# A change to a kernel

A Trainium2 kernel in raw Bass. Each change is traced through the code before it is run; then its result is given, and at the end why.

## The inputs

From the reference program:

~~~python
kernel_name = 'mk_xattn_ffn_d1_seqx_r8_81d914'
~~~

The reference program's inputs, by name, type and shape:

~~~text
x: float32 [8, 56, 128]
ctx_1024: float32 [8, 1500, 128]
mask_BxS_ik0: int32 [8, 56]
L0_xattn_Wq: float32 [128, 1024]
L0_xattn_Wkv: float32 [128, 2048]
L0_xattn_Wout: float32 [1024, 128]
L0_xattn_bout: float32 [128]
L0_ffn_w1: float32 [8, 128, 512]
L0_ffn_b1: float32 [8, 512]
L0_ffn_w2: float32 [8, 512, 128]
L0_ffn_b2: float32 [8, 128]
~~~

## The kernel

This version passes the check below.

~~~python
from contextlib import ExitStack
import concourse.bass as bass
from concourse import mybir
F32 = mybir.dt.float32
F32R = mybir.dt.float32r
I32 = mybir.dt.int32
ALU = mybir.AluOpType
ACT = mybir.ActivationFunctionType
AX = mybir.AxisListType
HEADS = 16
DIM_HEAD = 64
SCALE = DIM_HEAD ** -0.5
MASK_NEG = 1000000.0
LN_EPS = 1e-5
GELU_CUBIC = 0.044715
GELU_SLOPE = 2.0 * (2.0 / 3.141592653589793) ** 0.5
P = 128
class Batch:
    def __init__(self, i, off):
        self.i, self.off, self.parity = i, off, off % 2
    def at(self, c, k):
        if self.i is None:
            return c * self.off + k
        return self.i * (2 * c) + (c * self.off + k)
    def later(self, n):
        return Batch(self.i, self.off + n)
class Tally:
    def __init__(self, per_round, rounds):
        self.per_round, self.rounds, self.n, self.i, self.start = per_round, rounds, 0, None, 0
    def enter(self, i):
        self.i, self.start = i, self.n
    def leave(self):
        assert self.n - self.start == self.per_round, (self.n - self.start, self.per_round)
        self.i, self.n = None, self.start + self.per_round * self.rounds
    def value(self, n=None):
        n = self.n if n is None else n
        return n if self.i is None else self.i * self.per_round + n
    def add(self):
        self.n += 1
        return self.value()
def wait(eng, sem, value):
    if not isinstance(value, int) or value > 0:
        eng.wait_ge(sem, value)
def xattn_ffn(nc, x, ctx, ctx_t, mask_q, wq_t, wk_t, wv_t, w_out, b_out, w1, b1_t, w2, b2, out):
    B, N, D = x.shape
    M = ctx.shape[1]
    E, _, FF = w1.shape
    TM = 12
    MT = M // TM
    Q = HEADS * N
    QT = Q // P
    CH = Q // 2
    KM = 3
    MC = M // KM
    PAIRS = B // 2
    ROUNDS = PAIRS - 1
    FT = FF // P
    HP = HEADS // 2
    TOK = 64
    RING = 3
    assert D == P and MT * TM == M and QT * P == Q and MC * KM == M and E == B and TM % RING == 0
    MAX_AT = [(1, 1), (1, 2), (2, 0), (2, 1), (2, 2), (4, 1), (4, 2), (5, 0), (5, 1), (5, 2), (6, 0), (6, 2),
              (7, 0), (7, 1), (7, 2), (8, 1), (9, 0), (9, 1), (9, 2), (10, 0), (10, 1)]
    SUM_AT, Y_AT, ZT_AT, HID_AT, OUT_AT = (3, 0), (6, 1), (8, 0), (8, 2), (11, 2)
    SUM_DRAINED = (4, 0)
    FOLD_AT = [(3, 0), (3, 1), (3, 2), (4, 0)]
    assert len(MAX_AT) == QT * KM
    FIRST_JOBS = 4 + 1 + 2 * QT * KM + 4
    ROUND_JOBS = 2 * (QT * KM + 2) + 4
    with ExitStack() as stack:
        def sb(name, shape, dt=F32):
            return stack.enter_context(nc.sbuf_tensor(name, shape, dt))
        def sem(name):
            return stack.enter_context(nc.semaphore(name))
        ctx_raw = sb("ctx_raw", [P, TM, D])
        ctxt_raw = sb("ctxt_raw", [P, M])
        ctx_hi = sb("ctx_hi", [P, 2, TM, D], F32R)
        ctx_lo = sb("ctx_lo", [P, 2, TM, D], F32R)
        ctxt_hi = sb("ctxt_hi", [P, 2, M], F32R)
        ctxt_lo = sb("ctxt_lo", [P, 2, M], F32R)
        qk = sb("qk", [P, B, Q])
        qk_hi = sb("qk_hi", [P, 2, Q], F32R)
        qk_lo = sb("qk_lo", [P, 2, Q], F32R)
        ex = sb("ex", [P, RING, Q])
        ex_hi = sb("ex_hi", [P, RING, Q], F32R)
        ex_lo = sb("ex_lo", [P, RING, Q], F32R)
        ex_sum = sb("ex_sum", [P, 2, Q])
        shift_diag = sb("shift_diag", [P, 2, QT, P], F32R)
        chunk_max = sb("chunk_max", [P, KM, QT])
        row_max = sb("row_max", [P, 3, QT])
        att = sb("att", [P, Q])
        log_sum = sb("log_sum", [P, Q])
        inv_sum = sb("inv_sum", [P, Q])
        att_n = sb("att_n", [P, HEADS, P])
        wqk_raw = ex[:, :, :].rearrange("p r q -> p (r q)")[:, 0:2 * HP * P].rearrange("p (w j d) -> p w j d", w=2, j=HP)
        wvo_raw = att_n[:, :, :].rearrange("p (w j) d -> p w j d", w=2)
        w_qk = sb("w_qk", [P, HEADS, P])
        w_vo = sb("w_vo", [P, HEADS, P])
        w1_sb = sb("w1_sb", [P, 2, FF])
        w2_sb = sb("w2_sb", [P, 2, FT, P])
        b1_sb = sb("b1_sb", [P, E * FT])
        b2_sb = sb("b2_sb", [P, PAIRS, D])
        bout_sb = sb("bout_sb", [P, D])
        x_tok = sb("x_tok", [P, PAIRS, D])
        xn_tok = log_sum[:, 0:PAIRS * D].rearrange("p (i d) -> p i d", d=D)
        xn_t = inv_sum[:, 0:PAIRS * P].rearrange("p (i n) -> p i n", n=P)
        stats = sb("stats", [P, PAIRS, 6])
        meanvar = sb("meanvar", [P, PAIRS, 2])
        veps = sb("veps", [P, PAIRS])
        logv = sb("logv", [P, PAIRS])
        rstd0 = sb("rstd0", [P, PAIRS])
        corr = sb("corr", [P, PAIRS])
        rstd = sb("rstd", [P, PAIRS])
        mask_sb = sb("mask_sb", [P, B * QT], I32)
        negpen = sb("negpen", [P, B * QT])
        x1 = sb("x1", [P, D])
        x2 = sb("x2", [P, D])
        z = sb("z", [P, D])
        z_t = sb("z_t", [P, P])
        hid = sb("hid", [P, 2 * FT, TOK])
        hid_u = sb("hid_u", [P, 2 * FT, TOK])
        hid_e = sb("hid_e", [P, 2 * FT, TOK])
        out_sb = sb("out_sb", [P, D])
        ident = sb("ident", [P, P])
        ident8 = sb("ident8", [P, P])
        ones = sb("ones", [P, P])
        ones_r = sb("ones_r", [P, P], F32R)
        ps_s = stack.enter_context(nc.psum_tensor("ps_s", [P, 2, 2, 512], F32))
        ps_a = stack.enter_context(nc.psum_tensor("ps_a", [P, 2, 512], F32))
        ps_x = stack.enter_context(nc.psum_tensor("ps_x", [P, 2, 512], F32))
        x_in, wqk_in, wvo_in, small_in = sem("x_in"), sem("wqk_in"), sem("wvo_in"), sem("small_in")
        ctxt_in, ctx_in, ffn_in, out_stored = sem("ctxt_in"), sem("ctx_in"), sem("ffn_in"), sem("out_stored")
        x_zeroed, const_step, ident_ready, xb_ready = sem("x_zeroed"), sem("const_step"), sem("ident_ready"), sem("xb_ready")
        xn_ready, att_n_zeroed, qk_filled, qk_drained = sem("xn_ready"), sem("att_n_zeroed"), sem("qk_filled"), sem("qk_drained")
        ctxt_hi_ready, ctxt_lo_ready = sem("ctxt_hi_ready"), sem("ctxt_lo_ready")
        ctx_hi_ready, ctx_lo_ready = sem("ctx_hi_ready"), sem("ctx_lo_ready")
        qk_hi_ready, qk_lo_ready = sem("qk_hi_ready"), sem("qk_lo_ready")
        shift_ready = sem("shift_ready")
        scores_ready, ex_ready, ex_hi_ready, ex_lo_ready = sem("scores_ready"), sem("ex_ready"), sem("ex_hi_ready"), sem("ex_lo_ready")
        ex_summed, pv_done, att_ready = sem("ex_summed"), sem("pv_done"), sem("att_ready")
        job_ready, job_free = sem("job_ready"), sem("job_free")
        inv_ready, att_n_ready = sem("inv_ready"), sem("att_n_ready")
        var_ready, rstd_ready, z_ready = sem("var_ready"), sem("rstd_ready"), sem("z_ready")
        gelu_in_ready, gelu_exp_ready, gelu_ready = sem("gelu_in_ready"), sem("gelu_exp_ready"), sem("gelu_ready")
        gelu_capped, sigmoid_ready = sem("gelu_capped"), sem("sigmoid_ready")
        vec_step, act_step = sem("vec_step"), sem("act_step")
        block = stack.enter_context(nc.Block())
        def half(t):
            return t.rearrange("p (c q) -> p c q", c=2)
        def new_jobs():
            return Tally(ROUND_JOBS, ROUNDS)
        @block.sync
        def _(sp):
            sp.dma_start(wqk_raw[:, 0], wq_t).then_inc(wqk_in, 16)
            sp.dma_start(wqk_raw[:, 1], wk_t).then_inc(wqk_in, 16)
            def load_batch(b):
                n = b.at(1, 0)
                wait(sp, ctxt_lo_ready, b.at(KM, 0))
                sp.dma_start(ctxt_raw[:, :], ctx_t[bass.ds(n, 1), :, :].rearrange("a d m -> d (a m)")).then_inc(ctxt_in, 16)
                wait(sp, ctx_lo_ready, b.at(KM, 0))
                sp.dma_start(ctx_raw[0:MT, :, :], ctx[bass.ds(n, 1), :, :].rearrange("a (t p) d -> p (a t) d", t=TM)).then_inc(ctx_in, 16)
            def load_experts(i):
                sp.dma_start(w1_sb[:, :, :], w1[bass.ds(i * 2, 2), :, :].rearrange("e d f -> d e f")).then_inc(ffn_in, 16)
                for e in range(2):
                    sp.dma_start(w2_sb[:, e, :, :], w2[bass.ds(i * 2 + e, 1), :, :].rearrange("a (t p) d -> p (a t) d", p=P)).then_inc(ffn_in, 16)
            def store_pair(i, drained):
                sp.wait_ge(job_free, drained)
                for e in range(2):
                    sp.dma_start(out[bass.ds(i * 2 + e, 1), :, :].rearrange("a n d -> (a n) d"),
                                 out_sb[TOK * e:TOK * e + N, :]).then_inc(out_stored, 16)
            load_batch(Batch(None, 0))
            sp.dma_start(mask_sb[:, :], mask_q).then_inc(small_in, 16)
            sp.dma_start(b1_sb[:, :], b1_t).then_inc(small_in, 16)
            sp.dma_start(b2_sb[:, :, :], b2).then_inc(small_in, 16)
            sp.dma_start(bout_sb[:, :], b_out).then_inc(small_in, 16)
            sp.dma_start(wvo_raw[:, 0], wv_t).then_inc(wvo_in, 16)
            sp.dma_start(wvo_raw[:, 1], w_out).then_inc(wvo_in, 16)
            load_experts(0)
            load_batch(Batch(None, 1))
            load_batch(Batch(None, 2))
            with sp.Fori(0, ROUNDS - 1) as i:
                load_batch(Batch(i, 3))
                load_batch(Batch(i, 4))
                store_pair(i, i * ROUND_JOBS + FIRST_JOBS + ROUND_JOBS)
                load_experts(i + 1)
            load_batch(Batch(None, B - 1))
            store_pair(ROUNDS - 1, FIRST_JOBS + ROUNDS * ROUND_JOBS)
            load_experts(ROUNDS)
            store_pair(ROUNDS, FIRST_JOBS + ROUNDS * ROUND_JOBS + 2 + 2 + 4)
            sp.wait_ge(out_stored, 32 * PAIRS)
        @block.tensor
        def _(pe):
            jobs = new_jobs()
            def job():
                wait(pe, job_free, jobs.value(jobs.n - 1))
                bank = jobs.n % 2
                jobs.add()
                return ps_x[:, bank, :]
            def fold_job(raw, n):
                j0, r = 4 * (n // 2), n % 2
                bank = job()
                if n == 0:
                    pe.wait_ge(wqk_in if raw is wqk_raw else wvo_in, 32)
                for j in range(j0, j0 + 4):
                    mm = nc.tensor.matmul(bank[:, (j - j0) * P:(j - j0 + 1) * P],
                                          raw[64 * r:64 * r + 64, 0, j, :], raw[64 * r:64 * r + 64, 1, j, :],
                                          start=True, stop=True)
                mm.then_inc(job_ready, 1)
            def scores(b, t, between):
                u = b.parity
                wait(pe, ex_hi_ready, b.at(TM, t - 1))
                if t == 0:
                    if b.i is None and b.off == 0:
                        pe.wait_ge(qk_drained, HEADS)
                    pe.wait_ge(ctxt_lo_ready, b.at(KM, KM))
                    pe.wait_ge(qk_lo_ready, b.at(2, 2))
                rows = slice(t * MT, (t + 1) * MT)
                chunks = [slice(c * CH, (c + 1) * CH) for c in range(2)]
                dst = [ps_s[0:MT, t % 2, c, 0:CH] for c in range(2)]
                for n, (a, q) in enumerate([(ctxt_hi, qk_hi), (ctxt_hi, qk_lo), (ctxt_lo, qk_hi)]):
                    if n == 2:
                        between()
                    for c in range(2):
                        nc.tensor.matmul(dst[c], a[:, u, rows], q[:, u, chunks[c]], start=(n == 0), stop=False)
                if t == 0:
                    pe.wait_ge(shift_ready, b.at(1, 1))
                diag = shift_diag[:, u, :, :].rearrange("p t q -> p (t q)")
                for c in range(2):
                    mm = nc.tensor.matmul(dst[c], ones_r[:, 0:MT], diag[:, chunks[c]], start=False, stop=True)
                mm.then_inc(scores_ready, 1)
            def probs_ctx(b, t, between=None):
                u = b.parity
                pe.wait_ge(ex_lo_ready, b.at(TM, t + 1))
                if t == 0:
                    pe.wait_ge(ctx_lo_ready, b.at(KM, KM))
                    wait(pe, att_ready, b.at(1, 0))
                terms = [(ctx_hi, ex_hi), (ctx_hi, ex_lo), (ctx_lo, ex_hi)]
                for n, (a, e) in enumerate(terms):
                    if n == 2 and between is not None:
                        between()
                    for c in range(2):
                        mm = nc.tensor.matmul(ps_a[:, c, 0:CH], a[0:MT, u, t, :], e[0:MT, t % RING, c * CH:(c + 1) * CH],
                                              start=(t == 0 and n == 0), stop=(t == TM - 1 and n == 2))
                mm.then_inc(pv_done, 1)
            def max_job(b, k, t):
                bank = job()
                u = b.parity
                nc.tensor.matmul(bank[:, 0:MC], qk_hi[:, u, t * P:(t + 1) * P], ctxt_hi[:, u, k * MC:(k + 1) * MC],
                                 start=True, stop=True).then_inc(job_ready, 1)
            def sum_jobs(b):
                pe.wait_ge(ex_summed, b.at(TM - 1, TM - 1))
                for c in range(2):
                    nc.tensor.matmul(job()[:, 0:CH], ones[0:MT, :], ex_sum[0:MT, b.parity, c * CH:(c + 1) * CH],
                                     start=True, stop=True).then_inc(job_ready, 1)
            def y_job(pair):
                bank = job()
                pe.wait_ge(att_n_ready, pair.at(1, 4))
                for h in range(HEADS):
                    mm = nc.tensor.matmul(bank[:, 0:D], att_n[:, h, :], w_vo[:, h, :], start=(h == 0), stop=(h == HEADS - 1))
                mm.then_inc(job_ready, 1)
            zt_drained = [None]
            def zt_job(pair):
                bank = job()
                pe.wait_ge(z_ready, pair.at_pair(1))
                nc.tensor.transpose(bank[:, 0:P], z[:, :], ident[:, :]).then_inc(job_ready, 1)
                zt_drained[0] = jobs.value()
            def hidden_job(pair):
                bank = job()
                pe.wait_ge(job_free, zt_drained[0])
                pe.wait_ge(ffn_in, pair.at_pair(1, 48))
                for e in range(2):
                    for f in range(FT):
                        g = e * FT + f
                        mm = nc.tensor.matmul(bank[:, g * TOK:(g + 1) * TOK], w1_sb[:, e, f * P:(f + 1) * P],
                                              z_t[:, e * TOK:(e + 1) * TOK], start=True, stop=True)
                mm.then_inc(job_ready, 1)
            def out_job(pair):
                bank = job()
                pe.wait_ge(gelu_ready, pair.at_pair(1))
                for e in range(2):
                    for f in range(FT):
                        mm = nc.tensor.matmul(bank[e * TOK:(e + 1) * TOK, 0:D], hid[:, e * FT + f, :], w2_sb[:, e, f, :],
                                              start=(f == 0), stop=(f == FT - 1))
                mm.then_inc(job_ready, 1)
            def iteration(b, prepare=True, pair=None):
                def jobs_at(at):
                    if b.off == 0 and at in FOLD_AT:
                        fold_job(wvo_raw, FOLD_AT.index(at))
                    if b.off > 0 and at == SUM_AT:
                        sum_jobs(b.later(-1))
                    if prepare and at in MAX_AT:
                        k, t = divmod(MAX_AT.index(at), QT)
                        if t == 0:
                            pe.wait_ge(ctxt_hi_ready, b.later(1).at(KM, k + 1))
                        if (k, t) == (0, 0):
                            pe.wait_ge(qk_hi_ready, b.later(1).at(1, 0))
                        max_job(b.later(1), k, t)
                    if pair is not None:
                        for place, do in ((Y_AT, y_job), (ZT_AT, zt_job), (HID_AT, hidden_job), (OUT_AT, out_job)):
                            if at == place:
                                do(pair)
                for t in range(TM):
                    scores(b, t, lambda: jobs_at((t, 0)))
                    jobs_at((t, 1))
                    if t >= 2:
                        probs_ctx(b, t - 2, lambda: jobs_at((t, 2)))
                    elif b.off > 0:
                        probs_ctx(b.later(-1), TM - 2 + t, lambda: jobs_at((t, 2)))
                    else:
                        jobs_at((t, 2))
            for n in range(4):
                fold_job(wqk_raw, n)
            bank = job()
            pe.wait_ge(xn_ready, 1)
            pe.wait_ge(ident_ready, 1)
            for i in range(PAIRS):
                mm = nc.tensor.transpose(bank[:, i * P:(i + 1) * P], xn_tok[:, i, :], ident[:, :])
            mm.then_inc(job_ready, 1)
            pe.wait_ge(job_free, jobs.value())
            maxima = 0
            for h in range(HEADS + 1):
                if h < HEADS:
                    wait(pe, qk_drained, h - 3)
                    nc.tensor.matmul(ps_s[:, h // 2 % 2, h % 2, 0:B * N].rearrange("p (b n) -> p b n", b=B), w_qk[:, h, :],
                                     xn_t[:, :, :].rearrange("p i (e n) -> p (i e) n", e=2)[:, :, 0:N],
                                     start=True, stop=True).then_inc(qk_filled, 1)
                for _ in range(2 if h < HEADS else QT * KM):
                    t, k = divmod(maxima, KM)
                    if t < QT and (t + 1) * P <= h * N:
                        pe.wait_ge(qk_drained, -(-(t + 1) * P // N))
                        if maxima == 0:
                            pe.wait_ge(ctxt_hi_ready, KM)
                        max_job(Batch(None, 0), k, t)
                        maxima += 1
            iteration(Batch(None, 0))
            with pe.Fori(0, ROUNDS) as i:
                jobs.enter(i)
                iteration(Batch(i, 1))
                iteration(Batch(i, 2), pair=Pair(i))
            jobs.leave()
            last = Batch(None, B - 1)
            iteration(last, prepare=False)
            for t in range(TM - 2, TM):
                probs_ctx(last, t)
            sum_jobs(last)
            pair = Pair(None, ROUNDS)
            y_job(pair)
            zt_job(pair)
            hidden_job(pair)
            out_job(pair)
        @block.scalar
        def _(act):
            jobs = new_jobs()
            steps = Tally(2 * 2 + 1 + 1, ROUNDS)
            def exponentials(b, t):
                slot = t % RING
                src = ps_s[0:MT, t % 2, :, 0:CH]
                act.wait_ge(scores_ready, b.at(TM, t + 1))
                wait(act, ex_lo_ready, b.at(TM, t - RING + 1))
                wait(act, ex_summed, b.at(TM - 1, max(t - RING, 1)) if t >= RING else b.at(TM - 1, t - RING + 1))
                nc.scalar.activation(half(ex[0:MT, slot, :]), src, ACT.Exp, scale=SCALE).then_inc(ex_ready, 1)
                wait(act, pv_done, b.at(TM, t - RING + 1))
                nc.scalar.activation(half(ex_hi[0:MT, slot, :]), src, ACT.Exp, scale=SCALE).then_inc(ex_hi_ready, 1)
            def ctxt_hi_chunk(b, k):
                act.wait_ge(ctxt_in, b.at(16, 16))
                nc.scalar.copy(ctxt_hi[:, b.parity, k * MC:(k + 1) * MC], ctxt_raw[:, k * MC:(k + 1) * MC]).then_inc(ctxt_hi_ready, 1)
            def ctx_hi_chunk(b, k):
                act.wait_ge(ctx_in, b.at(16, 16))
                tiles = slice(k * TM // KM, (k + 1) * TM // KM)
                nc.scalar.copy(ctx_hi[0:MT, b.parity, tiles, :], ctx_raw[0:MT, tiles, :]).then_inc(ctx_hi_ready, 1)
            def qk_hi_part(b):
                src = qk[:, b.off, :] if b.i is None else qk[:, bass.ds(b.at(1, 0), 1), :].rearrange("p a q -> p (a q)")
                nc.scalar.copy(qk_hi[:, b.parity, :], src).then_inc(qk_hi_ready, 1)
            def att_out(b):
                act.wait_ge(pv_done, b.at(TM, TM))
                wait(act, att_n_ready, b.at(2, 0))
                nc.scalar.copy(half(att[:, :]), ps_a[:, :, 0:CH]).then_inc(att_ready, 1)
            def inverse_sums(b):
                for c in range(2):
                    n = jobs.n
                    jobs.add()
                    cols = slice(c * CH, (c + 1) * CH)
                    act.wait_ge(job_ready, jobs.value(n + 1))
                    if c == 0:
                        wait(act, att_n_ready, b.at(2, 0))
                    nc.scalar.activation(log_sum[:, cols], ps_x[:, n % 2, 0:CH], ACT.Ln).then_inc(act_step, 1)
                    act.wait_ge(act_step, steps.add())
                    nc.scalar.activation(inv_sum[:, cols], log_sum[:, cols], ACT.Exp, scale=-1.0).then_inc(inv_ready, 1)
            def inverse_std(n, value):
                act.wait_ge(var_ready, value)
                nc.scalar.activation(logv[:, 0:n], veps[:, 0:n], ACT.Ln).then_inc(act_step, 1)
                act.wait_ge(act_step, steps.add())
                nc.scalar.activation(rstd0[:, 0:n], logv[:, 0:n], ACT.Exp, scale=-0.5).then_inc(rstd_ready, 1)
            def gelu_exp(pair):
                act.wait_ge(gelu_in_ready, pair.at_pair(1))
                nc.scalar.activation(hid_e[:, :, :], hid_u[:, :, :], ACT.Exp, scale=-GELU_SLOPE).then_inc(gelu_exp_ready, 1)
            def gelu_sigmoid(pair):
                act.wait_ge(gelu_capped, pair.at_pair(1))
                nc.scalar.activation(hid_e[:, :, :], hid_u[:, :, :], ACT.Ln, bias=1.0).then_inc(act_step, 1)
                act.wait_ge(act_step, steps.add())
                nc.scalar.activation(hid_u[:, :, :], hid_e[:, :, :], ACT.Exp, scale=-1.0).then_inc(sigmoid_ready, 1)
            def iteration(b, prepare=True, pair=None):
                for t in range(TM):
                    if t == SUM_AT[0] and b.off > 0:
                        jobs.n += sum(at < SUM_AT for at in MAX_AT) if prepare else 0
                        inverse_sums(b.later(-1))
                        jobs.n += sum(at > SUM_AT for at in MAX_AT) if prepare else 0
                        jobs.n += 4 if pair is not None else 0
                    if pair is not None:
                        if t == Y_AT[0] + 1:
                            inverse_std(1, pair.at_pair(2))
                        if t == HID_AT[0] + 2:
                            gelu_exp(pair)
                        if t == HID_AT[0] + 3:
                            gelu_sigmoid(pair)
                    exponentials(b, t)
                    if prepare and t == 0:
                        qk_hi_part(b.later(1))
                    if t == 1 and b.off > 0:
                        att_out(b.later(-1))
                    if prepare and t < KM:
                        ctxt_hi_chunk(b.later(1), t)
                    if prepare and 6 <= t < 6 + KM:
                        ctx_hi_chunk(b.later(1), t - 6)
            pair_x = x.rearrange("(i e) n d -> e n i d", e=2)
            act.wait_ge(x_zeroed, 1)
            for e in range(2):
                act.dma_start(x_tok[TOK * e:TOK * e + N, :, :], pair_x[e]).then_inc(x_in, 16)
            nc.scalar.preload_act_table_set("natural_log_exp_and_others")
            inverse_std(PAIRS, 1)
            for k in range(KM):
                ctxt_hi_chunk(Batch(None, 0), k)
            for h in range(HEADS):
                act.wait_ge(qk_filled, h + 1)
                src = ps_s[:, h // 2 % 2, h % 2, 0:B * N]
                nc.scalar.copy(qk[:, :, h * N:(h + 1) * N], src.rearrange("p (b n) -> p b n", b=B))
                last = nc.scalar.copy(qk_hi[:, 0, h * N:(h + 1) * N], src[:, 0:N])
                last.then_inc(qk_drained, 1)
            for k in range(KM):
                ctx_hi_chunk(Batch(None, 0), k)
            jobs.n = FIRST_JOBS
            iteration(Batch(None, 0))
            with act.Fori(0, ROUNDS) as i:
                jobs.enter(i)
                steps.enter(i)
                iteration(Batch(i, 1))
                iteration(Batch(i, 2), pair=Pair(i))
            jobs.leave()
            steps.leave()
            last = Batch(None, B - 1)
            iteration(last, prepare=False)
            att_out(last)
            inverse_sums(last)
            pair = Pair(None, ROUNDS)
            inverse_std(1, pair.at_pair(2))
            gelu_exp(pair)
            gelu_sigmoid(pair)
        @block.vector
        def _(dve):
            jobs = new_jobs()
            steps = Tally(2 * (3 + 2) + 2 + 4 + 1, ROUNDS)
            def step(ins):
                ins.then_inc(vec_step, 1)
                dve.wait_ge(vec_step, steps.add())
            def filled():
                n = jobs.n
                dve.wait_ge(job_ready, jobs.value(n + 1))
                jobs.add()
                return ps_x[:, n % 2, :]
            def lo_part(b, t):
                slot = t % RING
                dve.wait_ge(ex_hi_ready, b.at(TM, t + 1))
                wait(dve, pv_done, b.at(TM, t - RING + 1))
                nc.vector.tensor_tensor(ex_lo[0:MT, slot, :], ex[0:MT, slot, :], ex_hi[0:MT, slot, :].bitcast(F32),
                                        ALU.subtract).then_inc(ex_lo_ready, 1)
            def max_part(k, t):
                nc.vector.tensor_reduce(chunk_max[:, k, t:t + 1], filled()[:, 0:MC], AX.X, ALU.max).then_inc(job_free, 1)
            def shifts(b):
                dve.wait_ge(job_free, jobs.value())
                step(nc.vector.tensor_reduce(row_max[:, 0, :], chunk_max[:, :, :].rearrange("p k t -> p t k"), AX.X, ALU.max))
                pen = negpen[:, b.off * QT:(b.off + 1) * QT] if b.i is None else negpen[:, bass.ds(b.at(QT, 0), QT)]
                step(nc.vector.scalar_tensor_tensor(out=row_max[:, 1, :], in0=row_max[:, 0, :], scalar=SCALE, in1=pen,
                                                    op0=ALU.mult, op1=ALU.add))
                step(nc.vector.scalar_tensor_tensor(out=row_max[:, 2, :], in0=row_max[:, 1, :], scalar=-1.0, in1=pen,
                                                    op0=ALU.mult, op1=ALU.add))
                nc.vector.tensor_tensor(shift_diag[:, b.parity, :, :],
                                        ident8[:, :].unsqueeze(1).to_broadcast([P, QT, P]),
                                        row_max[:, 2, :].unsqueeze(2).to_broadcast([P, QT, P]), ALU.mult).then_inc(shift_ready, 1)
            def normalise_att(b):
                for c in range(2):
                    bank = filled()
                    cols = slice(c * CH, (c + 1) * CH)
                    dve.wait_ge(inv_ready, b.at(2, c + 1))
                    nc.vector.tensor_tensor(log_sum[:, cols], bank[:, 0:CH], inv_sum[:, cols], ALU.mult).then_inc(job_free, 1)
                    dve.wait_ge(job_free, jobs.value())
                    step(nc.vector.scalar_tensor_tensor(out=inv_sum[:, cols], in0=log_sum[:, cols], scalar=2.0, in1=inv_sum[:, cols],
                                                        op0=ALU.subtract, op1=ALU.mult, reverse0=True))
                    if c == 0:
                        dve.wait_ge(att_ready, b.at(1, 1))
                    heads = slice(c * HP, (c + 1) * HP)
                    nc.vector.tensor_tensor(att_n[:, heads, TOK * b.parity:TOK * b.parity + N],
                                            att[:, cols].rearrange("p (h n) -> p h n", n=N),
                                            inv_sum[:, cols].rearrange("p (h n) -> p h n", n=N), ALU.mult).then_inc(att_n_ready, 1)
            def refine_rstd(n, value):
                dve.wait_ge(rstd_ready, value)
                step(nc.vector.tensor_tensor(corr[:, 0:n], veps[:, 0:n], rstd0[:, 0:n], ALU.mult))
                step(nc.vector.tensor_tensor(rstd[:, 0:n], corr[:, 0:n], rstd0[:, 0:n], ALU.mult))
                step(nc.vector.tensor_scalar(corr[:, 0:n], rstd[:, 0:n], -0.5, 1.5, ALU.mult, ALU.add))
                step(nc.vector.tensor_tensor(rstd[:, 0:n], corr[:, 0:n], rstd0[:, 0:n], ALU.mult))
            def residual(pair):
                bank = filled()
                nc.vector.tensor_tensor(x1[:, :], bank[:, 0:D], pair.pick(x_tok), ALU.add).then_inc(job_free, 1)
                dve.wait_ge(job_free, jobs.value())
                step(nc.vector.bn_stats(stats[:, 0, :], x1[:, :]))
                nc.vector.tensor_tensor(x2[:, :], x1[:, :], pair.pick(b2_sb), ALU.add)
                step(nc.vector.bn_aggr(meanvar[:, 0, :], stats[:, 0, :]))
                nc.vector.tensor_scalar(veps[:, 0:1], meanvar[:, 0, 1:2], LN_EPS, None, ALU.add).then_inc(var_ready, 1)
            def normalise(pair):
                refine_rstd(1, pair.at_pair(2))
                nc.vector.tensor_scalar(z[:, :], x1[:, :], meanvar[:, 0, 0:1], rstd[:, 0:1], ALU.subtract, ALU.mult).then_inc(z_ready, 1)
            def z_transposed():
                nc.vector.tensor_copy(z_t[:, :], filled()[:, 0:P]).then_inc(job_free, 1)
            def hidden(pair):
                bank = filled()
                n = 2 * FT
                b1 = b1_sb[:, pair.off * n:(pair.off + 1) * n] if pair.i is None else b1_sb[:, bass.ds(pair.i * n, n)]
                nc.vector.tensor_tensor(hid[:, :, :], bank.rearrange("p (g n) -> p g n", n=TOK),
                                        b1.unsqueeze(2).to_broadcast([P, n, TOK]), ALU.add).then_inc(job_free, 1)
                dve.wait_ge(job_free, jobs.value())
                step(nc.vector.scalar_tensor_tensor(out=hid_e[:, :, :], in0=hid[:, :, :], scalar=GELU_CUBIC, in1=hid[:, :, :],
                                                    op0=ALU.mult, op1=ALU.mult))
                nc.vector.scalar_tensor_tensor(out=hid_u[:, :, :], in0=hid_e[:, :, :], scalar=1.0, in1=hid[:, :, :],
                                               op0=ALU.add, op1=ALU.mult).then_inc(gelu_in_ready, 1)
            def gelu_cap(pair):
                dve.wait_ge(gelu_exp_ready, pair.at_pair(1))
                nc.vector.tensor_scalar(hid_u[:, :, :], hid_e[:, :, :], 2.0 ** 63, None, ALU.min).then_inc(gelu_capped, 1)
            def gelu(pair):
                dve.wait_ge(sigmoid_ready, pair.at_pair(1))
                nc.vector.tensor_tensor(hid[:, :, :], hid[:, :, :], hid_u[:, :, :], ALU.mult).then_inc(gelu_ready, 1)
            def output(pair):
                wait(dve, out_stored, pair.at_pair(0, 32))
                nc.vector.tensor_tensor(out_sb[:, :], filled()[:, 0:D], x2[:, :], ALU.add).then_inc(job_free, 1)
            def folded(dst, n):
                w = dst[:, :, :].rearrange("p (j r) d -> p r j d", r=2)[:, n % 2, 4 * (n // 2):4 * (n // 2) + 4, :]
                nc.vector.tensor_copy(w, filled().rearrange("p (j d) -> p j d", d=P)).then_inc(job_free, 1)
            def iteration(b, prepare=True, pair=None):
                def drain(at):
                    if b.off == 0 and at in FOLD_AT:
                        folded(w_vo, FOLD_AT.index(at))
                    if b.off > 0 and at == SUM_DRAINED:
                        normalise_att(b.later(-1))
                    if prepare and at in MAX_AT:
                        max_part(*divmod(MAX_AT.index(at), QT))
                    if pair is not None:
                        if at == Y_AT:
                            residual(pair)
                        if at == ZT_AT:
                            z_transposed()
                        if at == HID_AT:
                            hidden(pair)
                        if at == OUT_AT:
                            output(pair)
                for t in range(TM):
                    drain((t, 0))
                    if t > 0:
                        lo_part(b, t - 1)
                    elif b.off > 0:
                        lo_part(b.later(-1), TM - 1)
                    if pair is not None:
                        if t == ZT_AT[0] - 1:
                            normalise(pair)
                        if t == HID_AT[0] + 2:
                            gelu_cap(pair)
                        if t == HID_AT[0] + 3:
                            gelu(pair)
                    if prepare and t == TM - 1:
                        shifts(b.later(1))
                    drain((t, 1))
                    drain((t, 2))
            nc.vector.memset(x_tok[:, :, :], 0.0).then_inc(x_zeroed, 1)
            step(nc.vector.memset(ones[:, :], 1.0))
            step(nc.vector.tensor_copy(ones_r[:, :], ones[:, :]))
            dve.wait_ge(x_in, 32)
            for i in range(PAIRS):
                nc.vector.bn_stats(stats[:, i, :], x_tok[:, i, :]).then_inc(vec_step, 1)
                steps.add()
            dve.wait_ge(vec_step, steps.value())
            for i in range(PAIRS):
                nc.vector.bn_aggr(meanvar[:, i, :], stats[:, i, :]).then_inc(vec_step, 1)
                steps.add()
            dve.wait_ge(vec_step, steps.value())
            nc.vector.tensor_scalar(veps[:, 0:PAIRS], meanvar[:, :, 1], LN_EPS, None, ALU.add).then_inc(var_ready, 1)
            refine_rstd(PAIRS, 1)
            for i in range(PAIRS):
                nc.vector.tensor_scalar(xn_tok[:, i, :], x_tok[:, i, :], meanvar[:, i, 0:1], rstd[:, i:i + 1],
                                        ALU.subtract, ALU.mult).then_inc(vec_step, 1)
                steps.add()
            dve.wait_ge(vec_step, steps.value())
            dve.wait_ge(ident_ready, 1)
            nc.vector.tensor_scalar(ident8[:, :], ident[:, :], 1.0 / SCALE, None, ALU.mult).then_inc(xn_ready, 1)
            for n in range(4):
                folded(w_qk, n)
            nc.vector.tensor_copy(xn_t[:, :, :].rearrange("p i q -> p (i q)"), filled()).then_inc(job_free, 1)
            dve.wait_ge(small_in, 64)
            step(nc.vector.tensor_scalar(negpen[:, :], mask_sb[:, :], MASK_NEG, -MASK_NEG, ALU.mult, ALU.add))
            for i in range(PAIRS):
                ins = nc.vector.tensor_tensor(x_tok[:, i, :], x_tok[:, i, :], bout_sb[:, :], ALU.add)
                ins.then_inc(vec_step, 1)
                steps.add()
            dve.wait_ge(vec_step, steps.value())
            for t in range(QT):
                for k in range(KM):
                    max_part(k, t)
            shifts(Batch(None, 0))
            iteration(Batch(None, 0))
            dve.wait_ge(att_n_zeroed, 1)
            with dve.Fori(0, ROUNDS) as i:
                jobs.enter(i)
                steps.enter(i)
                iteration(Batch(i, 1))
                iteration(Batch(i, 2), pair=Pair(i))
            jobs.leave()
            steps.leave()
            last = Batch(None, B - 1)
            iteration(last, prepare=False)
            lo_part(last, TM - 1)
            normalise_att(last)
            pair = Pair(None, ROUNDS)
            residual(pair)
            normalise(pair)
            z_transposed()
            hidden(pair)
            gelu_cap(pair)
            gelu(pair)
            output(pair)
        @block.gpsimd
        def _(pool):
            def add_tile(b, t):
                pool.wait_ge(ex_ready, b.at(TM, t + 1))
                dst = ex_sum[0:MT, b.parity, :]
                left = ex[0:MT, 0, :] if t == 1 else dst
                if t > 1:
                    pool.wait_ge(ex_summed, b.at(TM - 1, t - 1))
                nc.gpsimd.tensor_tensor(dst, left, ex[0:MT, t % RING, :], ALU.add).then_inc(ex_summed, 1)
            def qk_lo_chunk(b, c):
                if b.i is None and b.off == 0:
                    pool.wait_ge(qk_drained, HP * (c + 1))
                else:
                    pool.wait_ge(qk_hi_ready, b.at(1, 0))
                cols = slice(c * CH, (c + 1) * CH)
                src = qk[:, b.off, cols] if b.i is None else qk[:, bass.ds(b.at(1, 0), 1), cols].rearrange("p a q -> p (a q)")
                nc.gpsimd.tensor_tensor(qk_lo[:, b.parity, cols], src, qk_hi[:, b.parity, cols].bitcast(F32),
                                        ALU.subtract).then_inc(qk_lo_ready, 1)
            def ctxt_lo_chunk(b, k):
                pool.wait_ge(ctxt_hi_ready, b.at(KM, k + 1))
                cols = slice(k * MC, (k + 1) * MC)
                nc.gpsimd.tensor_tensor(ctxt_lo[:, b.parity, cols], ctxt_raw[:, cols], ctxt_hi[:, b.parity, cols].bitcast(F32),
                                        ALU.subtract).then_inc(ctxt_lo_ready, 1)
            def ctx_lo_chunk(b, k):
                pool.wait_ge(ctx_hi_ready, b.at(KM, k + 1))
                tiles = slice(k * TM // KM, (k + 1) * TM // KM)
                nc.gpsimd.tensor_tensor(ctx_lo[0:MT, b.parity, tiles, :], ctx_raw[0:MT, tiles, :],
                                        ctx_hi[0:MT, b.parity, tiles, :].bitcast(F32), ALU.subtract).then_inc(ctx_lo_ready, 1)
            def iteration(b, prepare=True):
                for t in range(TM):
                    if t > 0:
                        add_tile(b, t)
                    if prepare and t in (1, 2):
                        qk_lo_chunk(b.later(1), t - 1)
                    if prepare and 3 <= t < 3 + KM:
                        ctxt_lo_chunk(b.later(1), t - 3)
                    if prepare and 8 <= t < 8 + KM:
                        ctx_lo_chunk(b.later(1), t - 8)
            nc.gpsimd.memset(ident[:, :], 0.0).then_inc(const_step, 1)
            pool.wait_ge(const_step, 1)
            nc.gpsimd.affine_select(out=ident[:, :], in_=ident[:, :], compare_op=ALU.not_equal, fill=1.0, base=0,
                                    pattern=[[-1, P]], channel_multiplier=1).then_inc(ident_ready, 1)
            for k in range(KM):
                ctxt_lo_chunk(Batch(None, 0), k)
            for c in range(2):
                qk_lo_chunk(Batch(None, 0), c)
            for k in range(KM):
                ctx_lo_chunk(Batch(None, 0), k)
            iteration(Batch(None, 0))
            pool.wait_ge(job_free, FIRST_JOBS - sum(at > FOLD_AT[-1] for at in MAX_AT))
            nc.gpsimd.memset(att_n[:, :, :], 0.0).then_inc(att_n_zeroed, 1)
            with pool.Fori(0, ROUNDS) as i:
                iteration(Batch(i, 1))
                iteration(Batch(i, 2))
            iteration(Batch(None, B - 1), prepare=False)
class Pair:
    def __init__(self, i, off=0):
        self.i, self.off = i, off
    def at_pair(self, k, c=1):
        return (self.off + k) * c if self.i is None else self.i * c + k * c
    def at(self, c, k):
        return self.off * 4 + k if self.i is None else self.i * 4 + k
    def pick(self, t):
        return t[:, self.off, :] if self.i is None else t[:, bass.ds(self.i, 1), :].rearrange("p a d -> p (a d)")
def kernel(x, ctx_1024, mask_BxS_ik0, L0_xattn_Wq, L0_xattn_Wkv, L0_xattn_Wout, L0_xattn_bout,
           L0_ffn_w1, L0_ffn_b1, L0_ffn_w2, L0_ffn_b2):
    import numpy as np
    import concourse.bacc as bacc
    from concourse.bass_utils import run_bass_kernel_spmd
    x, ctx, mask, wq, wkv, wout, bout, w1, b1, w2, b2 = (
        np.asarray(a) for a in (x, ctx_1024, mask_BxS_ik0, L0_xattn_Wq, L0_xattn_Wkv, L0_xattn_Wout, L0_xattn_bout,
                                L0_ffn_w1, L0_ffn_b1, L0_ffn_w2, L0_ffn_b2))
    B, N, D = x.shape
    inner = wq.shape[1]
    tok = 64
    by_pairs = lambda w: w.reshape(inner // P, P, D).transpose(1, 0, 2)
    mask_q = np.tile(mask, (1, HEADS)).reshape(B, -1, P).transpose(2, 0, 1).reshape(P, -1)
    b2_tok = np.zeros((P, B // 2, D), b2.dtype)
    for e in range(2):
        b2_tok[tok * e:tok * e + tok] = b2[e::2][None]
    arrays = {
        "x": x, "ctx": ctx, "ctx_t": ctx.transpose(0, 2, 1), "mask_q": mask_q,
        "wq_t": by_pairs(wq.T), "wk_t": by_pairs(wkv[:, :inner].T), "wv_t": by_pairs(wkv[:, inner:].T), "w_out": by_pairs(wout),
        "b_out": np.broadcast_to(bout[None], (P, D)),
        "w1": w1, "b1_t": b1.reshape(-1, P).T, "w2": w2, "b2": b2_tok,
    }
    arrays = {f"in_{k}": np.ascontiguousarray(a) for k, a in arrays.items()}
    nc = bacc.Bacc("TRN2", target_bir_lowering=False, num_devices=1)
    args = [nc.dram_tensor(k, a.shape, mybir.dt.from_np(a.dtype), kind="ExternalInput").ap() for k, a in arrays.items()]
    out = nc.dram_tensor("out_y", (B, N, D), F32, kind="ExternalOutput").ap()
    xattn_ffn(nc, *args, out)
    r = run_bass_kernel_spmd(nc, [arrays], core_ids=[0])
    return r.results[0]["out_y"]
~~~

## The check

Each version is built for the chip and then run in the instruction-level simulator with its race detector on. The run must end, and the outputs must be finite and agree with the reference within bounds. A version can fail by a data race, a semaphore race, a deadlock, NaN or inf, wrong values, a read of memory that it has not written, or a refusal by the build. The simulator fills memory that was never written with NaN and refuses most reads of bytes that still belong to an earlier tile. The race detector takes semaphore waits and drains, with what follows from them, as order. Queue order serves between TensorE's matmuls and transposes, except in the row-tile case below; on another engine it does not order a compute instruction's write after an earlier compute instruction's read, whatever the distance. It also counts as data races, when nothing orders them, two engines on one PSUM bank and 32-partition quadrant, reads included; two matmuls from different row tiles of one tiling mode into one bank and quadrant; and two Pool instructions in which different Q7 cores both read or both write the same 16 partitions, the cores being counted from each operand's start partition. A wait on an engine's compute instruction covers its earlier compute instructions. Most reads of SBUF or PSUM bytes last written under another tensor's name are refused, padding included.

## Change 1, to the kernel above

~~~diff
--- before.py
+++ after.py
@@ -64,9 +64,11 @@
     SUM_AT, Y_AT, ZT_AT, HID_AT, OUT_AT = (3, 0), (6, 1), (8, 0), (8, 2), (11, 2)
     SUM_DRAINED = (4, 0)
     FOLD_AT = [(3, 0), (3, 1), (3, 2), (4, 0)]
-    assert len(MAX_AT) == QT * KM
-    FIRST_JOBS = 4 + 1 + 2 * QT * KM + 4
-    ROUND_JOBS = 2 * (QT * KM + 2) + 4
+    SHIFT_AT = (0, 1)
+    SEEDED = TM - 2
+    assert len(MAX_AT) == QT * KM and SHIFT_AT < min(MAX_AT)
+    FIRST_JOBS = 4 + 1 + 2 * QT * KM + 2 + 4
+    ROUND_JOBS = 2 * (QT * KM + 2 + 2) + 4
     with ExitStack() as stack:
         def sb(name, shape, dt=F32):
             return stack.enter_context(nc.sbuf_tensor(name, shape, dt))
@@ -85,7 +87,8 @@
         ex_hi = sb("ex_hi", [P, RING, Q], F32R)
         ex_lo = sb("ex_lo", [P, RING, Q], F32R)
         ex_sum = sb("ex_sum", [P, 2, Q])
-        shift_diag = sb("shift_diag", [P, 2, QT, P], F32R)
+        shift_diag = sb("shift_diag", [P, QT, P], F32R)
+        shift_row = sb("shift_row", [P, Q])
         chunk_max = sb("chunk_max", [P, KM, QT])
         row_max = sb("row_max", [P, 3, QT])
         att = sb("att", [P, Q])
@@ -135,7 +138,7 @@
         ctxt_hi_ready, ctxt_lo_ready = sem("ctxt_hi_ready"), sem("ctxt_lo_ready")
         ctx_hi_ready, ctx_lo_ready = sem("ctx_hi_ready"), sem("ctx_lo_ready")
         qk_hi_ready, qk_lo_ready = sem("qk_hi_ready"), sem("qk_lo_ready")
-        shift_ready = sem("shift_ready")
+        shift_ready, seeded = sem("shift_ready"), sem("seeded")
         scores_ready, ex_ready, ex_hi_ready, ex_lo_ready = sem("scores_ready"), sem("ex_ready"), sem("ex_hi_ready"), sem("ex_lo_ready")
         ex_summed, pv_done, att_ready = sem("ex_summed"), sem("pv_done"), sem("att_ready")
         job_ready, job_free = sem("job_ready"), sem("job_free")
@@ -208,7 +211,11 @@
                 mm.then_inc(job_ready, 1)
             def scores(b, t, between):
                 u = b.parity
-                wait(pe, ex_hi_ready, b.at(TM, t - 1))
+                seed = t >= 2
+                if seed:
+                    pe.wait_ge(seeded, b.at(SEEDED, t - 1))
+                else:
+                    wait(pe, ex_hi_ready, b.at(TM, t - 1))
                 if t == 0:
                     if b.i is None and b.off == 0:
                         pe.wait_ge(qk_drained, HEADS)
@@ -221,13 +228,16 @@
                     if n == 2:
                         between()
                     for c in range(2):
-                        nc.tensor.matmul(dst[c], a[:, u, rows], q[:, u, chunks[c]], start=(n == 0), stop=False)
-                if t == 0:
+                        mm = nc.tensor.matmul(dst[c], a[:, u, rows], q[:, u, chunks[c]], start=(n == 0 and not seed),
+                                              stop=(n == 2 and seed), skip_group_check=seed)
+                if not seed:
                     pe.wait_ge(shift_ready, b.at(1, 1))
-                diag = shift_diag[:, u, :, :].rearrange("p t q -> p (t q)")
-                for c in range(2):
-                    mm = nc.tensor.matmul(dst[c], ones_r[:, 0:MT], diag[:, chunks[c]], start=False, stop=True)
+                    for c in range(2):
+                        mm = shift_rows(dst[c], MT, c, start=False)
                 mm.then_inc(scores_ready, 1)
+            def shift_rows(dst, rows, c, start):
+                diag = shift_diag[:, :, :].rearrange("p t q -> p (t q)")
+                return nc.tensor.matmul(dst, ones_r[:, 0:rows], diag[:, c * CH:(c + 1) * CH], start=start, stop=True)
             def probs_ctx(b, t, between=None):
                 u = b.parity
                 pe.wait_ge(ex_lo_ready, b.at(TM, t + 1))
@@ -284,6 +294,9 @@
                 mm.then_inc(job_ready, 1)
             def iteration(b, prepare=True, pair=None):
                 def jobs_at(at):
+                    if at == SHIFT_AT:
+                        for c in range(2):
+                            shift_rows(job()[:, 0:CH], P, c, start=True).then_inc(job_ready, 1)
                     if b.off == 0 and at in FOLD_AT:
                         fold_job(wvo_raw, FOLD_AT.index(at))
                     if b.off > 0 and at == SUM_AT:
@@ -361,6 +374,11 @@
                 nc.scalar.activation(half(ex[0:MT, slot, :]), src, ACT.Exp, scale=SCALE).then_inc(ex_ready, 1)
                 wait(act, pv_done, b.at(TM, t - RING + 1))
                 nc.scalar.activation(half(ex_hi[0:MT, slot, :]), src, ACT.Exp, scale=SCALE).then_inc(ex_hi_ready, 1)
+            def seed(b, t):
+                act.wait_ge(ex_hi_ready, b.at(TM, t - 1))
+                if t == 2:
+                    act.wait_ge(job_free, jobs.value())
+                nc.scalar.copy(ps_s[0:MT, t % 2, :, 0:CH], half(shift_row[0:MT, :])).then_inc(seeded, 1)
             def ctxt_hi_chunk(b, k):
                 act.wait_ge(ctxt_in, b.at(16, 16))
                 nc.scalar.copy(ctxt_hi[:, b.parity, k * MC:(k + 1) * MC], ctxt_raw[:, k * MC:(k + 1) * MC]).then_inc(ctxt_hi_ready, 1)
@@ -401,6 +419,8 @@
                 nc.scalar.activation(hid_u[:, :, :], hid_e[:, :, :], ACT.Exp, scale=-1.0).then_inc(sigmoid_ready, 1)
             def iteration(b, prepare=True, pair=None):
                 for t in range(TM):
+                    if t == 0:
+                        jobs.n += 2
                     if t == SUM_AT[0] and b.off > 0:
                         jobs.n += sum(at < SUM_AT for at in MAX_AT) if prepare else 0
                         inverse_sums(b.later(-1))
@@ -422,6 +442,8 @@
                         ctxt_hi_chunk(b.later(1), t)
                     if prepare and 6 <= t < 6 + KM:
                         ctx_hi_chunk(b.later(1), t - 6)
+                    if t + 2 < TM:
+                        seed(b, t + 2)
             pair_x = x.rearrange("(i e) n d -> e n i d", e=2)
             act.wait_ge(x_zeroed, 1)
             for e in range(2):
@@ -438,8 +460,9 @@
                 last.then_inc(qk_drained, 1)
             for k in range(KM):
                 ctx_hi_chunk(Batch(None, 0), k)
+            jobs.n = 4 + 1 + QT * KM
+            iteration(Batch(None, 0))
             jobs.n = FIRST_JOBS
-            iteration(Batch(None, 0))
             with act.Fori(0, ROUNDS) as i:
                 jobs.enter(i)
                 steps.enter(i)
@@ -483,7 +506,7 @@
                                                     op0=ALU.mult, op1=ALU.add))
                 step(nc.vector.scalar_tensor_tensor(out=row_max[:, 2, :], in0=row_max[:, 1, :], scalar=-1.0, in1=pen,
                                                     op0=ALU.mult, op1=ALU.add))
-                nc.vector.tensor_tensor(shift_diag[:, b.parity, :, :],
+                nc.vector.tensor_tensor(shift_diag[:, :, :],
                                         ident8[:, :].unsqueeze(1).to_broadcast([P, QT, P]),
                                         row_max[:, 2, :].unsqueeze(2).to_broadcast([P, QT, P]), ALU.mult).then_inc(shift_ready, 1)
             def normalise_att(b):
@@ -545,6 +568,10 @@
                 nc.vector.tensor_copy(w, filled().rearrange("p (j d) -> p j d", d=P)).then_inc(job_free, 1)
             def iteration(b, prepare=True, pair=None):
                 def drain(at):
+                    if at == SHIFT_AT:
+                        wait(dve, seeded, b.at(SEEDED, 0))
+                        for c in range(2):
+                            nc.vector.tensor_copy(shift_row[:, c * CH:(c + 1) * CH], filled()[:, 0:CH]).then_inc(job_free, 1)
                     if b.off == 0 and at in FOLD_AT:
                         folded(w_vo, FOLD_AT.index(at))
                     if b.off > 0 and at == SUM_DRAINED:
~~~

### Trace

**Step 1. The diff, hunk by hunk.**
- Constants: `SHIFT_AT = (0, 1)` and `SEEDED = TM - 2` are new. `FIRST_JOBS` grows by 2 and `ROUND_JOBS` by 4.
- SBUF: `shift_diag` loses its parity axis, and `shift_row` [P, Q] appears.
- Semaphore `seeded` is new.
- PE `scores`: tiles t >= 2 wait on `seeded`, use start=False and skip the shift matmuls. Tiles 0 and 1 keep them.
- PE helper `shift_rows`, and two new ps_x jobs at (0, 1).
- ACT `seed`: writes `ps_s[0:MT, t % 2, :, 0:CH]` from `shift_row`.
- ACT iteration: `jobs.n += 2` at t == 0, and seed(b, t + 2) at the end of each trip.
- ACT prologue: `jobs.n` is set to 4 + 1 + QT*KM before the first iteration and to `FIRST_JOBS` after it.
- DVE `shifts` writes the single `shift_diag`.
- DVE `drain` at (0, 1) waits on `seeded`, then copies two banks into `shift_row`.

**Step 2. Shapes and space.** `MAX_AT` has 21 entries and KM = 3, so QT = 7, Q = 896, N = 56 and CH = 448. `shift_diag` drops from 7168 to 3584 bytes per partition, and `shift_row` adds 3584, so the total is unchanged. A 448-column fp32 output is 1792 bytes, within one bank.

**Step 3. Does accumulation onto an ACT-written seed work?** The Trainium skill's PSUM page says that ScalarE writes leave the has_written bits alone, and that a matmul without the first flag adds where the bit is set. Tiles 0 and 1 run `start=(n == 0 and not seed)`, true for both parities and both c, on rows 0:MT and columns 0:448. That sets exactly the bits that tiles 2 to 11 need. Each later tile in the same parity has the same footprint, and no other tensor uses those banks once the prologue's qk matmuls are done. Every batch starts again with start=True. The seed therefore survives and is added to. The copy is a 4-byte write from SBUF into PSUM, which is legal on ScalarE. The seed value is ones times the diagonal, the same f32r product as before, on all 128 partitions.

**Step 4. Order on ps_s.** seed(b, 2) runs after exponentials(b, 0) and waits `ex_hi_ready` at 12*b + 1, so both ACT reads of tile 0 are complete. ACT has also waited for `scores_ready` of tile 0, so the PE write is complete. PE tile 2 waits `seeded` >= 10*b + 1. Tile 7 waits 10*b + 6, and tile 11 waits 10*b + 10. Ten seeds per batch match `SEEDED` = 10. Tiles 0 and 1 of the next batch wait `ex_hi_ready` at 12*b - 1 and 12*b, covering tiles 10 and 11 of the previous batch. This closes with `pe.wait_ge(seeded, b.at(SEEDED, t - 1))`.

**Step 5. Order on shift_row.** The first read, in seed(b, 2), waits `job_free` at `jobs.value()`. For batch 0 that is 26 + 2 = 28. PE has issued 4 folds, 1 transpose, 21 maxima and 2 shift jobs, also 28. For Batch(i, 1) the value is 54*i + 55, which is 53 + 2 in the first round. The overwrite for the next batch is held by `wait(dve, seeded, b.at(SEEDED, 0))`, which counts all ten seeds of the previous batch. Both directions are ordered.

**Step 6. Single shift_diag.** `shifts(b.later(1))` runs on DVE at t = 11. Could PE still be reading the diagonal of b? Its reads are in scores(b, 0), the (0, 1) jobs and scores(b, 1). DVE has by then waited on `job_ready` for the max job at (10, 1), and a wait on an engine's compute instruction covers its earlier compute instructions. PE's reads wait `shift_ready` at b + 1. No race arises here.

**Step 7. Deadlock.** DVE at (0, 1) needs all seeds of b - 1, which depend on nothing in b. PE issues the shift jobs after scores(b, 0), needing only earlier drains. ACT's seed(b, 2) needs those two drains, and PE's scores(b, 2) needs the seed. Every edge points backward in progress, so there is no cycle.

**Step 8. Job counts per round.** Off 1 has 2 shift + 2 sum + 21 max = 25. Off 2 has 29. The sum is 54 = `ROUND_JOBS`. The first batch ends at 26 + 2 + 4 + 21 = 53 = `FIRST_JOBS`. ACT reaches the sums at 53 + 2 + 5 = 60, bank 0, as PE does, and an even 54 keeps the parity. Pool's wait is 53 - 16 = 37, which equals 26 + 2 + 5 + 4, the end of the folds. All of these agree.

**Step 9. Job count of the last batch, on the SP queue.** `iteration(last, prepare=False)` still meets `SHIFT_AT`, which tests neither prepare nor pair. It now issues 2 shift jobs and then 2 sum jobs for batch B - 2. After it come 2 sum jobs for the last batch, then y, zt, hidden and out. That is 2 + 2 + 2 + 4 = 10 jobs after the rounds.

The SP line is untouched by any hunk: `store_pair(ROUNDS, FIRST_JOBS + ROUNDS * ROUND_JOBS + 2 + 2 + 4)`. It waits for 8 more, not 10. Before the change the total was 2 + 2 + 4 = 8, so the literal was exact.

With ten jobs, the eighth drain is `z_transposed`. The ninth is `hidden` and the tenth is `output`, which is what writes `out_sb`. `store_pair` then starts two DMAs that read `out_sb[TOK * e:TOK * e + N, :]`.

**Step 10. Is anything else holding that store back?** Before it, SP issues `load_experts(ROUNDS)`, which contains no wait. `output` waits `out_stored` at 32*ROUNDS, which covers only stores of earlier pairs. No wait orders the last store after the DVE write. After the eighth drain, DVE still has to do `hidden` and two exchanges with ACT for the gelu, and PE the output matmuls, so the store most likely reads the previous pair's rows. Either way, a DMA read and a DVE write of `out_sb` are unordered.

**Step 11. The other stores.** Those inside the loop wait i*54 + 53 + 54, the end of round i. The (ROUNDS - 1) store waits 53 + ROUNDS*54, also exact. Only the last one is short.

**Step 12. Weighing.** The seeding, the single diagonal and the per-round counts hold. The final store's threshold is short by the two shift jobs of the last batch, on every schedule. The stale data would also give wrong values, but the race detector should meet the unordered `out_sb` accesses first. The forecast is a data race on `out_sb`.

Verdict before the run: it fails with a data race (chance of passing: 3 in 100).

### Result

The version failed with a semaphore race.

~~~text
SemaphoreRace: DVE (I-3039) waits for semaphore $107 out_stored >= 96, which can be met by SP (I-147) (incremented it to 80), SP (I-148) (incremented it to 96) and also by SP (I-153) (incremented it to 112), SP (I-154) (incremented it to 128): on hardware the wait may pass after either.
~~~

## Trying a fix

Step 9 found the short threshold. With `ROUNDS` = 3, the literal waits for 53 + 162 + 8 = 223 drains, but `output` makes drain 225. SP (I-153) and (I-154), likely the last two stores, can therefore lift `out_stored` to 112 and 128 before DVE's wait for 96.

~~~diff
--- before.py
+++ after.py
@@ -190,5 +190,5 @@
             store_pair(ROUNDS - 1, FIRST_JOBS + ROUNDS * ROUND_JOBS)
             load_experts(ROUNDS)
-            store_pair(ROUNDS, FIRST_JOBS + ROUNDS * ROUND_JOBS + 2 + 2 + 4)
+            store_pair(ROUNDS, FIRST_JOBS + ROUNDS * ROUND_JOBS + 2 + 2 + 2 + 4)
             sp.wait_ge(out_stored, 32 * PAIRS)
         @block.tensor
~~~

The last store then waits for all ten drains after the rounds. The tenth is `output`, which follows its own wait for `out_stored` at 96, so the last increments come after that wait and the DMA reads follow the write of `out_sb`. No space is added, and exactly 225 drains exist, so the wait can be met. The remaining risk is a second fault in the seeding on `ps_s` or in `shift_row`, whose waits and counts hold on recount. Chance of passing: 90 in 100.

The patched version passed the check.

The pass confirms that waiting for all ten drains after the rounds removes the message, and that the seeding and `shift_row` pass with it; the patched version was not run on a chip. It cures the fault: the wait now names the drain by `output`, as it did before the change. It gives up no part of the change and adds no order beyond that. The code shows no other threshold to mend.

## Why change 1 failed

For a wait for at least a count, an increment that the wait did not count is safe if it is ordered after the wait, or after the increments that the wait counted. The Trainium skill's DMA page gives the arithmetic for two DMAs in flight on one semaphore: the later one's increments can fill the count. Before the change, the exact literal held the last stores until `output` had passed its wait on `out_stored`. With the short literal they are ordered neither after that wait nor after the previous pair's increments to 80 and 96: SP waits on `out_stored` only at its end, and none of the drains that it waits for follows a wait for 96.

A chip would be harmed too: nothing holds the last store until `out_sb` is written, so stale rows can be stored. This was not run there.

The trace in hindsight. Steps 9 and 10 reached the short threshold. The wrong part is the ranking in step 12, "the race detector should meet the unordered `out_sb` accesses first". Step 10 quoted the `out_stored` wait at 32*ROUNDS only to say that it "covers only stores of earlier pairs", and did not ask whether increments of the last stores could meet it. The printed code shows that they can: every store uses `.then_inc(out_stored, 16)`, and SP has no wait between `load_experts(ROUNDS)` and the last store other than the short one. DVE meets its `out_stored` wait before it writes `out_sb`, so the ambiguous wait comes before the conflicting write in DVE's order. Step 10's data race is real by the code, though the message does not report it; the patched version has neither.

To carry over. When added jobs shift a counted total, recount every literal threshold on every queue. If one is short before a DMA, check the accesses to its buffer, and also whether its increments can meet a wait that does not count them: they are safe only when ordered after that wait or after the increments that it counts.
